# A change to a kernel

A Trainium2 kernel in raw Bass. Each change is traced through the code before it is run; then its result is given, and at the end why.

## The inputs

From the reference program:

~~~python
kernel_name = 'mk_gnn_resnorm_d4_gnn_r8_8d980d'
~~~

The reference program's inputs, by name, type and shape:

~~~text
x: float32 [6250, 128]
src: int32 [106250]
dst: int32 [106250]
edge_attr_128: float32 [106250, 128]
L0_gnn_Wq: float32 [128, 128]
L0_gnn_Wk: float32 [128, 128]
L0_gnn_Wv: float32 [128, 128]
L0_gnn_Wnode: float32 [128, 128]
L0_gnn_Wedge: float32 [8, 128]
L0_gnn_Wgate: float32 [8, 128]
L1_gnn_W: float32 [128, 128]
L1_gnn_att_src: float32 [4, 32]
L1_gnn_att_dst: float32 [4, 32]
L2_gnn_W_src: float32 [128, 128]
L2_gnn_W_dst: float32 [128, 128]
L2_gnn_att: float32 [4, 32]
L2_gnn_bias: float32 [128]
L2_gnn_bn_gamma: float32 [128]
L2_gnn_bn_beta: float32 [128]
L3_gnn_Wq: float32 [64, 128]
L3_gnn_bq: float32 [64]
L3_gnn_Wk: float32 [64, 128]
L3_gnn_bk: float32 [64]
L3_gnn_Wv: float32 [64, 128]
L3_gnn_bv: float32 [64]
~~~

## The kernel

This version passes the check below. Parts that the changes do not touch are left out, as marked.

~~~python
from contextlib import ExitStack
import concourse.bass as bass
from concourse import mybir
F32 = mybir.dt.float32
BF16 = mybir.dt.bfloat16
I32 = mybir.dt.int32
ALU = mybir.AluOpType
ACT = mybir.ActivationFunctionType
X_AXIS = mybir.AxisListType.X
P = 128
N = 6250
E = 106250
F = 128
# ... lines 14 to 17 left out
NG = T // GT
SLOTS = 8
RING = 8
BATCH = 2
QS = RING // BATCH
BJ = BATCH * SLOTS
# ... lines 24 to 31 left out
FIRST_AT = BJ
# ... lines 33 to 39 left out
ER = 10
# ... lines 41 to 49 left out
def build(nc, x, src, dst, edge_attr, w, out):
    ctx = ExitStack()
    with ctx:
        c = Core()
        c.nc = nc
        def sb(name, shape, dt=F32, where=ctx):
            return where.enter_context(nc.sbuf_tensor(name, shape, dt))
        def sem(name, where=ctx):
            return where.enter_context(nc.semaphore(name))
        c.sb, c.sem = sb, sem
        c.passed = sem("passed")
# ... lines 61 to 71 left out
        c.logit_d = dram("logit_d", [(CAP + RING) // BATCH, P, BJ * 4])
# ... lines 73 to 75 left out
        c.K = sb("K", [P, T, F])
        c.O = sb("O", [P, T * O_W])
        c.M = sb("M", [P, T, 8])
        c.S = sb("S", [P, T, 8])
        c.rs = sb("rs", [P, T, 8])
# ... lines 81 to 94 left out
        c.pass_sems = ([sem(f"rec{u}") for u in range(QS)], sem("batch"), sem("lg"), sem("ex"), sem("weighed"), sem("acc"), sem("taken"), sem("here"))
        c.project_sems = tuple(sem("p_" + n) for n in ("turned", "copied", "mm", "rows", "scat", "free", "summed", "rooted",
                                                         "closed", "staged"))
        c.y_out = sem("y_out")
# ... lines 99 to 102 left out
        edge_pass(c, "L0")
# ... lines 104 to 107 left out
        edge_pass(c, "L2")
        batch_statistics(c)
        project(c, 3)
        edge_pass(c, "L3a")
# ... lines 112 to 114 left out
def constants(c):
    nc = c.nc
    iota_done, made = c.sem("iota_done"), c.sem("const_made")
    with nc.Block() as block:
# ... lines 119 to 125 left out
        def _(dve):
# ... lines 127 to 134 left out
            nc.vector.tensor_reduce(c.valid[96:P, 0:1], c.ident[96:P, 0:LAST], X_AXIS, ALU.add)
# ... lines 136 to 144 left out
def prepare(c):
    nc, w, sem = c.nc, c.w, c.sem
    with ExitStack() as local:
        sb = lambda n, s, d=F32: c.sb(n, s, d, local)
        ps = lambda n, s: local.enter_context(nc.psum_tensor(n, s, F32))
# ... lines 150 to 157 left out
        pT = [ps(f"pT{i}", [P, 4, P]) for i in range(3)]
        pO = [ps(f"pO{i}", [P, ER, 16]) for i in range(2)]
        w_in, w_ready, w_t = sem("eg_w_in"), sem("eg_w_ready"), sem("eg_w_t")
        feat_in = [sem(f"feat_in{i}") for i in range(FS)]
        tr_done, tr_copied, mm_done, res_done = sem("eg_tr"), sem("eg_copied"), sem("eg_mm"), sem("eg_res")
        res_out = [sem(f"res_out{i}") for i in range(2)]
        heads_out, heads_in, pads = sem("heads_out"), sem("heads_in"), sem("pads")
        wins, gwins, zero_done = sem("wins"), sem("gwins"), sem("zero_done")
# ... lines 166 to 174 left out
        node_done, blk_done, rows_used = sem("node_done"), sem("blk_done"), sem("rows_used")
        rows_in = [sem(f"rows_in{i}") for i in range(2)]
# ... lines 177 to 187 left out
        kflat = c.K[:].rearrange("p t f -> p (t f)")
# ... lines 189 to 198 left out
        small = ps("small", [P, 512])
        pn, pt, pj, pcum = small[:, 0:T], small[0:T, 64:64 + P], small[:, 256:256 + 2 * T], small[:, 400:400 + QS]
        pc = [ps(f"pc{i}", [P, 512]) for i in range(2)]
        mats, shifted, hot_done, counted, counts_got, rank_done = (
            sem(n) for n in ("so_mats", "so_shift", "so_hot", "so_counted", "so_got", "so_rank"))
        order_out, order_in, ids_done, x_in = sem("order_out"), sem("order_in"), sem("ids_done"), sem("x_in")
        LW = LIST_W
# ... lines 206 to 211 left out
        item = sb("item", [P, LW])
# ... lines 213 to 219 left out
        nb_f = sb("nb", [1, 1])
        nb_i = sb("nbi", [1, 1], I32)
        before = sb("before", [P, P])
# ... lines 223 to 225 left out
        tr, dj_done, bcast, meta_done, meta_out, rows_done, rows_sum = (
            sem(n) for n in ("il_tr", "il_dj", "il_bc", "il_meta", "il_out", "il_rows", "il_rsum"))
# ... lines 228 to 234 left out
        mrow_in = [sem(f"ir_meta{h}") for h in range(2)]
        off_done, rec_done = sem("ir_off"), sem("ir_rec")
        win_in = [sem(f"ir_win{h}") for h in range(2)]
        rec_out = [sem(f"ir_out{h}") for h in range(2)]
# ... lines 239 to 241 left out
        with nc.Block() as block:
            @block.sync
            def _(sp):
# ... lines 245 to 262 left out
                at = n_win = 0
                def gate_windows(steps, end):
                    for par in range(2):
                        sp.wait_ge(res_out[par], res_count(steps, par))
                    sp.dma_start(c.gate_win[at:end, :], bass.AP(c.edge_gate.tensor, 16 * at, [[16, end - at], [1, 16 * SLOTS]])).then_inc(gwins, 16)
                    return end
                for i in range(2, ESTEPS):
# ... lines 270 to 273 left out
                    if done >= WIN_EVERY and done % WIN_EVERY == 0:
                        at = gate_windows(done, done * P * ER - SLOTS)
# ... lines 276 to 363 left out
            def _(pool):
# ... lines 365 to 367 left out
                nc.gpsimd.iota(item[:], pattern=[[1, LW]], base=0, channel_multiplier=LW, **io).then_inc(node_done, 1)
# ... lines 369 to 397 left out
                nb = body_count(c, pool)
# ... lines 399 to 415 left out
                with pool.Fori(0, nb) as b:
                    windows(b, 1)
                    with pool.If(b < nb - 1):
                        bring(b + 1, 0)
                    put(b, 0)
                    with pool.If(b < nb - 1):
# ... lines 422 to 424 left out
                for h in range(2):
                    pool.wait_ge(rec_out[h], nb * 16)
# ... lines 427 to 429 left out
            def _(dve):
# ... lines 431 to 449 left out
                def find_row(g):
# ... lines 451 to 453 left out
                    v.tensor_reduce(cnt[:], less[:], X_AXIS, ALU.add)
# ... lines 455 to 458 left out
                def find_in_row(g):
# ... lines 460 to 463 left out
                    v.tensor_reduce(cnt[:], less[:, :, 0:BLK], X_AXIS, ALU.add)
# ... lines 465 to 497 left out
                v.tensor_reduce(rank[:], incl.rearrange("p (b t) -> p t b", t=T), X_AXIS, ALU.add)
# ... lines 499 to 507 left out
                v.tensor_reduce(jmax[:, 0:1], pt, X_AXIS, ALU.max)
# ... lines 509 to 524 left out
                ib = item[:].unsqueeze(2).to_broadcast([P, LW, T])
# ... lines 526 to 532 left out
                v.tensor_reduce(tile_of[:], past, X_AXIS, ALU.add)
# ... lines 534 to 538 left out
                v.tensor_reduce(base[:], past, X_AXIS, ALU.add)
                v.tensor_reduce(jm[:], begun, X_AXIS, ALU.add)
                dve.drain()
                v.tensor_tensor(s0[:], item[:], base[:], ALU.subtract)
# ... lines 543 to 556 left out
                for u in range(QS):
                    last = v.tensor_tensor_scan(cum[:, :, u], pair[:, :, u], zw[:, 0:LW // RING], 0.0, ALU.add, ALU.add)
                last.then_inc(rows_done, 1)
# ... lines 560 to 567 left out
                nb = body_count(c, dve)
# ... lines 569 to 580 left out
                def record(b, h, again):
# ... lines 582 to 585 left out
                    for q in range(h * (QS // 2), (h + 1) * (QS // 2)):
                        two = slice(q * BATCH, (q + 1) * BATCH)
                        v.tensor_copy(rec[:, q, 0:BJ], win[:, two, :].rearrange("p i j -> p (i j)"))
# ... lines 589 to 597 left out
                with dve.If(nb > 1):
                    offsets(1, 0)
                record(0, 1, False)
                with dve.Fori(1, nb) as b:
                    offsets(b, 1)
                    record(b, 0, True)
                    with dve.If(b < nb - 1):
# ... lines 605 to 609 left out
    both = eng.value_load(word, min_val=0, max_val=TILE_BASE * (T - 1) + T - 1)
# ... lines 611 to 620 left out
def load_weights(c):
    nc, w = c.nc, c.w
    c.wt = c.sb("wt", [P, WT_W])
    c.att2 = c.sb("att2", [P, F])
    c.att2_relu = c.sb("att2_relu", [P, F])
# ... lines 626 to 629 left out
    w_in, turned = c.sem("w_in"), c.sem("w_turned")
    with ExitStack() as local:
        raw = c.sb("raw", [P, 6, F], F32, local)
        att1 = c.sb("att1", [P, 2, F], F32, local)
        tmp = c.sb("w_tmp", [P, 4, F], F32, local)
        dots = c.sb("w_dots", [P, 4, 4], F32, local)
        pw = local.enter_context(nc.psum_tensor("pw", [P, 8, F], F32))
        with nc.Block() as block:
            @block.sync
            def _(sp):
# ... lines 640 to 643 left out
                sp.dma_start(c.wt[:, SRC2:SRC2 + F], w["L2_gnn_W_src"]).then_inc(w_in, 16)
                sp.dma_start(c.wt[:, DST2:DST2 + F], w["L2_gnn_W_dst"]).then_inc(w_in, 16)
# ... lines 646 to 648 left out
                for to, of in ((att1[:, 0, :], flat(w["L1_gnn_att_src"])), (att1[:, 1, :], flat(w["L1_gnn_att_dst"])),
# ... lines 650 to 652 left out
                    sp.dma_start(to, of.to_broadcast(list(to.shape))).then_inc(w_in, 16)
# ... lines 654 to 662 left out
            def _(dve):
                v = nc.vector
                dve.wait_ge(turned, 1)
                v.tensor_copy(c.wt[:, 0:5 * F].rearrange("p (a f) -> p a f", f=F), pw[:, 0:5, :])
                v.tensor_copy(c.wt[:, KQ3:KQ3 + F], pw[:, 5, :])
                v.tensor_scalar(c.att2_relu[:], c.att2[:], 0.8, None, ALU.mult)
                v.tensor_tensor(tmp[:, 0:2, :], pw[:, 4, :].unsqueeze(1).to_broadcast([P, 2, F]), att1[:], ALU.mult)
                v.tensor_tensor(tmp[:, 2, :], c.wt[:, SRC2:SRC2 + F], c.att2[:], ALU.mult)
                v.tensor_tensor(tmp[:, 3, :], c.wt[:, DST2:DST2 + F], c.att2[:], ALU.mult)
                dve.drain()
                v.tensor_reduce(dots[:].rearrange("p a h -> p (a h)"), tmp[:].rearrange("p a (h d) -> p (a h) d", h=4), X_AXIS, ALU.add)
                dve.drain()
                v.tensor_copy(c.wt[:, W1 + F:W1 + F + 8], dots[:, 0:2, :].rearrange("p a h -> p (a h)"))
                v.tensor_scalar(c.wt[:, SRC2 + F:SRC2 + F + 4], dots[:, 2, :], 0.2, None, ALU.mult)
                v.tensor_scalar(c.wt[:, DST2 + F:DST2 + F + 4], dots[:, 3, :], 0.2, None, ALU.mult)
def project(c, layer):
    nc = c.nc
    last = layer == 5
    R = 0 if last else TABLE_W[layer]
# ... lines 682 to 686 left out
    with ExitStack() as local:
        sb = lambda n, s, d=F32: c.sb(tag + n, s, d, local)
        ps = lambda n, s: local.enter_context(nc.psum_tensor(tag + n, s, F32))
        xg = sb("xg", [P, GT, F])
        xT = sb("xT", [P, 2, F])
        st = None if last else sb("st", [P, GT, R])
# ... lines 693 to 696 left out
        pX = [ps(f"pX{i}", [P, 512]) for i in range(2)]
        pW = [ps(f"pW{i}", [P, 512]) for i in range(BANKS)]
        turned, copied, mm_done, rows_done, scat, stage_free, summed, rooted, closed, staged = c.project_sems
        first = layer == 0
        with nc.Block() as block:
            @block.gpsimd
            def _(pool):
                if last:
# ... lines 705 to 712 left out
                with pool.Fori(0, NG) as g:
                    G = g + NG * layer
                    nc.gpsimd.tensor_copy(c.id_st[:], c.ids[:, bass.ds(g * GT, GT)])
                    pool.drain()
                    for k in range(GT):
                        pool.wait_ge(rows_done, G * GT + (k + 2))
# ... lines 719 to 721 left out
                    pool.wait_ge(scat, (G + 1) * (16 * GT))
                    pool.sem_inc(stage_free, 1)
            if products:
                @block.tensor
                def _(pe):
                    def turn(G, k):
                        if k == 0:
                            pe.wait_ge(staged, G + 1)
                        if k >= 2:
                            pe.wait_ge(copied, G * GT + (k - 1))
# ... lines 732 to 734 left out
                    with pe.Fori(0, NG) as g:
                        G = g + NG * layer
                        turn(G, 0)
                        for k in range(GT):
                            if k + 1 < GT:
                                turn(G, k + 1)
                            pe.wait_ge(copied, G * GT + (k + 1))
                            pe.wait_ge(rows_done, G * GT + (1 + max(0, k - BANKS + 1)))
                            nc.tensor.matmul(pW[k % BANKS][:, 0:width], xT[:, k % 2, :], c.wt[:, col:col + width],
                                             start=True, stop=True).then_inc(mm_done, 1)
            if products or closes:
                @block.scalar
                def _(act):
# ... lines 748 to 754 left out
                    def tiles(g, a, b):
                        G = g + NG * layer
# ... lines 757 to 763 left out
                        for k in range(a, b):
                            act.wait_ge(turned, G * GT + (k + 1))
                            if k >= 2:
                                act.wait_ge(mm_done, G * GT + k)
# ... lines 768 to 775 left out
            def _(dve):
# ... lines 777 to 783 left out
                def at(a, t, n, n0=0):
                    return a[:, bass.ds(t, 1), n0:n0 + n].rearrange("p a f -> p (a f)")
                def wide(a):
                    return a[:].unsqueeze(2).to_broadcast([P, GT, F])
                def close_sums(g):
                    x = group(c.X, g)
                    if layer == 4:
# ... lines 791 to 796 left out
                        v.tensor_reduce(var[:], tmp[:], X_AXIS, ALU.add).then_inc(summed, 1)
# ... lines 798 to 807 left out
                    if layer == 3:
                        v.tensor_tensor(tmp[:], group(c.K, g), over_tiles(c.gamma[:], [P, GT, F]), ALU.mult)
# ... lines 810 to 827 left out
                    v.tensor_reduce(mean[:], x, X_AXIS, ALU.add)
# ... lines 829 to 835 left out
                    v.tensor_reduce(var[:], tmp[:], X_AXIS, ALU.add).then_inc(summed, 1)
# ... lines 837 to 848 left out
                def rows(g):
                    G = g + NG * layer
                    if last:
                        return
                    dve.wait_ge(stage_free, G + 1)
                    held(c, dve)
                    for k in range(GT):
                        t = g * GT + k
                        here = at(c.K, t, F)
                        if products:
                            dve.wait_ge(mm_done, G * GT + (k + 2))
# ... lines 860 to 864 left out
                        elif layer in (1, 2):
# ... lines 866 to 868 left out
                            v.tensor_copy(at(c.adst, t, 4), W[:, width - 4:width])
                            v.tensor_copy(at(c.S, t, 4), W[:, F:F + 4])
                            v.tensor_copy(at(O4, t, F + 4).rearrange("p (h d) -> p h d", h=4)[:, :, 0:F // 4],
                                          W[:, 0:F].rearrange("p (h d) -> p h d", h=4))
                        elif layer == 3:
                            v.tensor_tensor(st[:, k, 0:64], W[:, 0:64], c.bkq[:, 0:64], ALU.add)
                            v.tensor_tensor(here[:, 0:64], W[:, 64:F], c.bkq[:, 64:F], ALU.add)
                            v.tensor_copy(st[:, k, 64:R], at(c.X, t, F))
                        else:
                            v.tensor_copy(st[:, k, 0:F], at(c.X, t, F))
                            v.tensor_copy(st[:, k, F:F + 1], c.g[:, bass.ds(t, 1)])
                        dve.drain().then_inc(rows_done, 1)
                    if layer in (1, 2):
# ... lines 882 to 885 left out
                        if layer == 2:
                            z = tmp[:].rearrange("p t (h d) -> p (t h) d", h=4)
                            v.tensor_tensor(z, o[:, :, 0:F // 4], group(c.K, g).rearrange("p t (h d) -> p (t h) d", h=4), ALU.add)
                            dve.drain()
                            v.scalar_tensor_tensor(tmp[:], tmp[:], 0.0, over_tiles(c.att2_relu[:], [P, GT, F]), ALU.max, ALU.mult)
                            dve.drain()
                            v.tensor_reduce(recip[:], z, X_AXIS, ALU.add)
# ... lines 893 to 914 left out
def node_product(c):
    nc = c.nc
    with ExitStack() as local:
        ps = lambda n, s: local.enter_context(nc.psum_tensor(n, s, F32))
        og = c.sb("og", [P, 2, GT, F], F32, local)
        oT = c.sb("oT", [P, 2, F], F32, local)
        pX = [ps(f"cX{i}", [P, 512]) for i in range(2)]
        pW = [ps(f"cW{i}", [P, 4, P]) for i in range(4)]
        staged, turned, copied, mm_done, taken, used = (c.sem("c0_" + n) for n in ("staged", "turned", "copied", "mm", "taken", "used"))
        H, D = 8, F // 8
        with nc.Block() as block:
            @block.vector
            def _(dve):
                v = nc.vector
                o = sums_view(c, H).rearrange("p t (h d) -> p (t h) d", h=H)
                r = c.rs[:].rearrange("p t h -> p (t h)")
# ... lines 931 to 951 left out
            def _(pe):
# ... lines 953 to 959 left out
                for n in range(T):
# ... lines 961 to 966 left out
                    nc.tensor.matmul(pW[half % 4][:, n % GT % 4, :], oT[:, n % 2, :], c.wt[:, NODE0:NODE0 + F],
# ... lines 968 to 975 left out
def batch_statistics(c):
    nc = c.nc
    full = [P, T, F]
    with ExitStack() as local:
        mean = c.sb("mean", [P, F], F32, local)
        sd = c.sb("sd", [P, F], F32, local)
        pm = local.enter_context(nc.psum_tensor("pm", [P, F], F32))
        pv = local.enter_context(nc.psum_tensor("pv", [P, F], F32))
        rows_done, summed, centred, squared, var_sum, rooted = (
            c.sem("c2_" + n) for n in ("rows", "sum", "cen", "sq", "var", "root"))
        cuts = [0, 16, 32, T]
        with nc.Block() as block:
            @block.vector
            def _(dve):
                v = nc.vector
                H, D = 4, F // 4
                o = sums_view(c, H).rearrange("p t (h d) -> p (t h) d", h=H)
                r = c.rs[:].rearrange("p t h -> p (t h)")[:, 0:T * H]
                v.tensor_scalar(r, o[:, :, D], 1e-30, None, ALU.max)
                dve.drain()
                v.reciprocal(r, r)
                dve.drain()
                for a, b in zip(cuts, cuts[1:]):
                    k = c.K[:, a:b, :]
                    v.tensor_tensor(k.rearrange("p t (h d) -> p (t h) d", h=H), o[:, a * H:b * H, 0:D],
                                    r[:, a * H:b * H].unsqueeze(2).to_broadcast([P, (b - a) * H, D]), ALU.mult)
                    dve.drain()
                    v.tensor_tensor(k, k, over_tiles(c.bias[:], [P, b - a, F]), ALU.add).then_inc(rows_done, 1)
                dve.wait_ge(summed, 1)
                v.tensor_scalar(mean[:], pm[:], 1.0 / N, None, ALU.mult)
                dve.drain()
                for a, b in zip(cuts, cuts[1:]):
                    v.tensor_tensor(c.K[:, a:b, :], c.K[:, a:b, :], over_tiles(mean[:], [P, b - a, F]), ALU.subtract).then_inc(centred, 1)
                dve.wait_ge(rooted, 1)
                v.reciprocal(sd[:], sd[:])
                dve.drain()
                v.tensor_tensor(c.gamma[:], sd[:], c.gamma[:], ALU.mult)
            @block.tensor
            def _(pe):
                def sum_nodes(to, rows, ready, done):
                    for n, (a, b) in enumerate(zip(cuts, cuts[1:])):
                        pe.wait_ge(ready, n + 1)
                        for t in range(a, b):
                            mm = nc.tensor.matmul(to[:], (c.valid if t == T - 1 else c.ones)[:], rows[:, t, :],
                                                  start=t == 0, stop=t == T - 1)
                    mm.then_inc(done, 1)
                sum_nodes(pm, c.K, rows_done, summed)
                sum_nodes(pv, flat_rows(c), squared, var_sum)
            @block.scalar
            def _(act):
                sq = flat_rows(c)
                for n, (a, b) in enumerate(zip(cuts, cuts[1:])):
                    act.wait_ge(centred, n + 1)
                    nc.scalar.activation(sq[:, a:b, :], c.K[:, a:b, :], ACT.Square).then_inc(squared, 1)
                act.wait_ge(var_sum, 1)
                nc.scalar.activation(sd[:], pv[:], ACT.Sqrt, bias=c.eps[:], scale=1.0 / N).then_inc(rooted, 1)
HEADS = {"L0": 8, "L1": 4, "L2": 4, "L3a": 4, "L3c": 1}
TABLE = {"L0": 0, "L1": 1, "L2": 2, "L3a": 3, "L3c": 4}
PASSES = ["L0", "L1", "L2", "L3a", "L3c"]
def sums_view(c, H, more=0):
    w = F + H + more
    return c.O[:, 0:T * w].rearrange("p (t w) -> p t w", w=w)
def edge_pass(c, kind):
    nc = c.nc
    H, tab = HEADS[kind], c.tab[TABLE[kind]]
    R = TABLE_W[TABLE[kind]]
    D = F // H
    tag = kind + "_"
    grand = kind == "L3a"
    rows_at = 64 if grand else F if kind == "L0" else 0
    W = 4 * F if grand else F + H + (kind == "L3c")
    C = 5 if kind == "L3c" else H
    with ExitStack() as local:
        sb = lambda n, s, d=F32: c.sb(tag + n, s, d, local)
        meta = sb("meta", [1, QS, BATCH * 4], I32)
        rec = sb("rec", [P, QS, REC], I32)
        got = sb("got", [P, QS, BJ, R])
        gate = sb("gate", [P, QS, BJ, 16]) if kind == "L0" else None
        raw = sb("raw", [P, QS, BJ, 4]) if kind in ("L3a", "L3c") else None
# ... lines 1055 to 1063 stand in the diff
        A = sb("A", [P, W]) if grand else None
        collapse = sb("col", [P, W]) if grand else None
        rS = sb("rS", [P, H])
        acc = [local.enter_context(nc.psum_tensor(tag + f"acc{i}", [P, 512], F32)) for i in range(BATCH)]
        got_in = [c.sem(tag + f"got{q}") for q in range(QS)]
        raw_out = [c.sem(tag + f"ro{q}") for q in range(QS)] if kind == "L3a" else None
        raw_in = [c.sem(tag + f"ri{q}") for q in range(QS)] if kind == "L3c" else None
        raw_done = c.sem(tag + "rd") if kind == "L3a" else None
        z_done, relu_done = (c.sem(tag + "z"), c.sem(tag + "relu")) if kind == "L2" else (None, None)
        rec_in, batch_done, lg_done, ex_done, w_done, acc_done, taken, here = c.pass_sems
        n_pass = PASSES.index(kind)
        maskf = rec[:].bitcast(F32)
        O = flat_rows(c) if grand else sums_view(c, H, 1 if kind == "L3c" else 0)
        last_meta = sb("last_meta", [1, 2, BATCH * 4], I32)
        on_act = 2 if grand else 0
        act_w_done = c.sem(tag + "aw") if grand else None
        m0 = 4 if kind == "L3c" else 0
        with nc.Block() as block:
            @block.gpsimd
            def _(pool):
                nc.gpsimd.memset(got[:, QS // 2:QS, :, :], 0.0)
            @block.vector
# ... lines 1086 to 1091 stand in the diff
                    v.memset(c.O[:], 0.0)
                if kind not in ("L1", "L2"):
                    v.memset(c.M[:, :, m0:m0 + H], LOWEST)
                if grand:
                    v.memset(c.S[:], 0.0)
                    v.memset(A[:], 0.0)
        with nc.Block() as block:
            @block.sync
            def _(sp):
                nb = body_count(c, sp)
                def fill(b, q):
                    s = b * QS + q
                    sp.wait_ge(batch_done, (b + nb * n_pass) * QS + (q + 1))
                    if grand:
                        held(c, sp)
                        sp.wait_ge(act_w_done, b * RING + (q + 1) * BATCH)
                    sp.dma_start(meta[:, q, :], c.meta_d[bass.ds(s, 1), :]).then_inc(rec_in[q], 16)
                    sp.dma_start(rec[:, q, :], c.rec_d[bass.ds(s, 1), :, :].rearrange("o p c -> (o p) c")).then_inc(rec_in[q], 16)
                    if kind == "L3c":
                        sp.dma_start(raw[:, q, :, :].rearrange("p j h -> p (j h)"),
                                     c.logit_d[bass.ds(s, 1), :, :].rearrange("o p c -> (o p) c")).then_inc(raw_in[q], 16)
                def arrived(b, q):
                    sp.wait_ge(rec_in[q], (b + nb * n_pass) * 32 + 32)
                    held(c, sp)
                    gathers = sp.value_load(meta[0:1, q, 3:4], min_val=1, max_val=CAP * SLOTS)
                    sp.wait_ge(got_in[q], (gathers + (b + 1) * BATCH) * 16 if kind == "L0" else gathers * 16)
                    sp.sem_inc(here, 1)
                for q in range(QS):
                    fill(0, q)
                with sp.Fori(0, nb) as b:
                    for q in range(QS):
                        arrived(b, q)
                        if q >= 1:
                            with sp.If(b < nb - 1):
                                fill(b + 1, q - 1)
                        else:
                            with sp.If(b > 0):
                                fill(b, QS - 1)
            @block.gpsimd
            def _(pool):
                nb = body_count(c, pool)
                with pool.Fori(0, nb) as b:
                    for q in range(QS):
                        pool.wait_ge(rec_in[q], (b + nb * n_pass) * 32 + 32)
                        held(c, pool)
                        for i in range(BATCH):
                            used = pool.value_load(meta[0:1, q, 4 * i + 1:4 * i + 2], min_val=0, max_val=SLOTS)
                            if kind == "L0":
                                pool.indirect_dma_start(out=gate[:, q, i * SLOTS:(i + 1) * SLOTS, :].rearrange("p j h -> p (j h)"),
                                                        out_offset=None, in_=c.gate_win,
                                                        in_offset=bass.IndirectOffsetOnAxis(ap=rec[:, q, FIRST_AT + i:FIRST_AT + i + 1], axis=0)
                                                        ).then_inc(got_in[q], 16)
                            for j in range(i * SLOTS, (i + 1) * SLOTS):
                                with pool.If(used > j - i * SLOTS):
                                    pool.indirect_dma_start(out=got[:, q, j, :], out_offset=None, in_=tab,
                                                            in_offset=bass.IndirectOffsetOnAxis(ap=rec[:, q, j:j + 1], axis=0)).then_inc(got_in[q], 16)
            @block.scalar
            def _(act):
                nb = body_count(c, act)
                if kind == "L3a":
                    act.sem_inc(act_w_done, RING)
                    for q in range(QS):
                        act.sem_inc(raw_out[q], 16)
                with act.Fori(0, nb) as b:
                    for q in range(QS):
                        if kind == "L2":
                            act.wait_ge(z_done, b * QS + (q + 1))
                            nc.scalar.activation(prod[:], prod[:], ACT.Relu).then_inc(relu_done, 1)
                        if kind == "L3a":
                            act.wait_ge(raw_done, b * QS + (q + 1))
# ... lines 1162 to 1170 stand in the diff
                                for j in range(SLOTS):
# ... lines 1172 to 1178 stand in the diff
                        act.wait_ge(raw_out[q], nb * 16 + 16)
                    held(c, act)
            @block.tensor
            def _(pe):
                if n_pass == 0:
                    pe.sem_inc(acc_done, RING)
                nb = body_count(c, pe)
                with pe.Fori(0, nb) as b:
                    for u in range(RING):
                        pe.wait_ge(taken, (b + nb * n_pass) * RING + (u + 1))
                        pe.wait_ge(w_done, (b + nb * n_pass) * RING + (u + 1))
                        if grand:
                            pe.wait_ge(act_w_done, b * RING + (RING + u + 1))
                        for j in range(SLOTS):
                            mm = nc.tensor.matmul(acc[u % BATCH][:, 0:W], c.ident[:], wrow[:, u % BATCH, j, :],
                                                  start=(j == 0), stop=(j == SLOTS - 1))
                        mm.then_inc(acc_done, 1)
            @block.vector
            def _(dve):
                v = nc.vector
                if n_pass == 0:
                    dve.sem_inc(batch_done, QS)
                    dve.sem_inc(taken, BATCH)
                nb = body_count(c, dve)
                tiles = {}
                def at(a, q, i, n, n0=0):
                    return a[:, bass.ds(tiles[q][i], 1), n0:n0 + n].rearrange("p a f -> p (a f)")
                def over(ap, n=SLOTS):
                    return ap.unsqueeze(1).to_broadcast([ap.shape[0], n, ap.shape[1]])
                def item(i):
                    return slice(i * SLOTS, (i + 1) * SLOTS)
                def arrive(b, q):
                    dve.wait_ge(rec_in[q], (b + nb * n_pass) * 32 + 32)
                    if kind == "L3c":
                        dve.wait_ge(raw_in[q], b * 16 + 16)
                    if kind == "L3a":
                        dve.wait_ge(raw_out[q], b * 16 + 16)
# ... lines 1216 to 1229 stand in the diff
                        v.tensor_scalar(l, l, 5.0, -5.0, ALU.min, ALU.max)
                        dve.drain()
                        v.tensor_tensor(l, l, gate[:, q, :, 0:8], ALU.add)
                        dve.drain()
                        v.scalar_tensor_tensor(l, l, L0_SCALE, wide, ALU.mult, ALU.add)
                    elif kind == "L1":
                        for i in range(BATCH):
                            v.tensor_tensor(lg[:, q, item(i), :], G[:, item(i), F:F + 4], over(at(c.adst, q, i, 4)), ALU.add)
                        dve.drain()
                        v.scalar_tensor_tensor(l, l, 0.2, l, ALU.mult, ALU.max)
                        dve.drain()
# ... lines 1241 to 1247 stand in the diff
                        v.tensor_reduce(l, prod[:].rearrange("p j (h d) -> p j h d", h=H), X_AXIS, ALU.add)
                        v.tensor_tensor(wt[:], wt[:], wide, ALU.add)
# ... lines 1250 to 1257 stand in the diff
                        v.scalar_tensor_tensor(raw[:, q, :, :], l, 0.25, wide, ALU.mult, ALU.add)
                        dve.drain().then_inc(raw_done, 1)
                        l = raw[:, q, :, :]
                    else:
                        for i in range(BATCH):
                            v.tensor_tensor(lg[:, q, item(i), 0:4], raw[:, q, item(i), :], over(at(c.M, q, i, 4)), ALU.subtract)
                            v.scalar_tensor_tensor(lg[:, q, item(i), 4], G[:, item(i), F], c.g[:, bass.ds(tiles[q][i], 1)],
                                                   mask[:, item(i)], ALU.add, ALU.add)
                    dve.drain()
                    v.tensor_reduce(mx[:], l.rearrange("p (i j) h -> p i h j", i=BATCH), X_AXIS, ALU.max)
                    dve.drain()
                    for i in range(BATCH):
                        M = at(c.M, q, i, H, m0)
                        v.tensor_tensor(mnew[:, i, :], M, mx[:, i, :], ALU.max)
                        dve.drain()
                        v.tensor_tensor(lg[:, q, BJ + i, m0:m0 + H], M, mnew[:, i, :], ALU.subtract)
                        last = v.tensor_tensor(lg[:, q, item(i), m0:m0 + H], l[:, item(i), :], over(mnew[:, i, :]), ALU.subtract)
                        if i == BATCH - 1:
                            last.then_inc(lg_done, 1)
                        dve.drain()
                        v.tensor_copy(M, mnew[:, i, :])
                        if i < BATCH - 1:
                            dve.drain()
# ... lines 1281 to 1315 stand in the diff
                    else:
                        parts = to.rearrange("p j (h d) -> p j h d", h=H)
                        a = wt[:, item(i), :] if kind == "L0" else ei
                        v.tensor_copy(parts[:, :, :, D], ei)
                        v.tensor_tensor(parts[:, :, :, 0:D], x.rearrange("p j (h d) -> p j h d", h=H),
                                        a.unsqueeze(3).to_broadcast([P, SLOTS, H, D]), ALU.mult).then_inc(w_done, 1)
# ... lines 1322 to 1328 stand in the diff
                    elif kind == "L3c":
                        o, n = at(O, q, i, W).unsqueeze(1), W
                    else:
                        o, n = at(O, q, i, W).rearrange("p (h d) -> p h d", h=H), D + 1
                    v.tensor_tensor(o, o, corr.unsqueeze(2).to_broadcast([P, H, n]), ALU.mult)
                    dve.drain()
                    if grand:
                        v.reciprocal(rS[:], rS[:])
                    dve.wait_ge(acc_done, (b + nb * n_pass) * RING + (RING + q * BATCH + i + 1))
                    v.tensor_tensor(o, o, acc[i][:, 0:W].rearrange("p (h d) -> p h d", h=H), ALU.add).then_inc(taken, 1)
                    if i == 0 or grand:
                        dve.drain()
                    if grand and after is None:
                        mean_of_heads(q, i)
                    elif grand:
                        with dve.If(tiles[q][i] < after):
                            mean_of_heads(q, i)
                def mean_of_heads(q, i):
                    v.tensor_tensor(collapse[:].rearrange("p (h f) -> p h f", h=H), A[:].rearrange("p (h d) -> p h d", h=H),
                                    rS[:].unsqueeze(2).to_broadcast([P, H, F]), ALU.mult)
                    v.tensor_copy(at(c.rs, q, i, H), rS[:])
                    dve.drain()
# ... lines 1351 to 1358 stand in the diff
                    weigh(b, q, 0)
                    if q >= 1:
                        add_up(b, q - 1, 1, tiles[q][0])
                    elif again:
                        add_up(b - 1, QS - 1, 1, tiles[0][0])
                    weigh(b, q, 1)
                    release()
                def old_tiles():
                    for n in range(2):
                        tiles[QS - 2 + n] = two_tiles(c, dve, last_meta[0:1, n, 7:8])
                def body(b, again):
                    for q in range(QS):
                        arrive(b, q)
                        if q >= QS - 2:
                            v.tensor_copy(last_meta[:, q - QS + 2, :], meta[:, q, :])
                        if kind == "L2":
                            add_rows(b, q)
                        if q >= 1:
                            finish(b, q - 1, again)
                            logits(b, q)
                            add_up(b, q - 1, 0, tiles[q - 1][1])
                        else:
                            if again:
                                held(c, dve)
                                old_tiles()
                                finish(b - 1, QS - 1)
                            logits(b, q)
                            if again:
                                add_up(b - 1, QS - 1, 0, tiles[QS - 1][1])
                body(0, False)
                with dve.Fori(1, nb) as b:
                    body(b, True)
                old_tiles()
                finish(nb - 1, QS - 1)
                add_up(nb - 1, QS - 1, 0)
                add_up(nb - 1, QS - 1, 1)
_INS = ("x", "src", "dst", "edge_attr_128")
def kernel(**inputs):
    import numpy as np
    import concourse.bacc as bacc
    from concourse.bass_utils import run_bass_kernel_spmd
    nc = bacc.Bacc("TRN2", target_bir_lowering=False, num_devices=1)
    arrays, aps = {}, {}
    for name in inputs:
        a = np.ascontiguousarray(inputs[name])
        arrays["in_" + name] = a
        aps[name] = nc.dram_tensor("in_" + name, a.shape, mybir.dt.from_np(a.dtype), kind="ExternalInput").ap()
    out = nc.dram_tensor("out_x", (N, F), F32, kind="ExternalOutput").ap()
    weights = {name: ap for name, ap in aps.items() if name not in _INS}
    build(nc, aps["x"], aps["src"], aps["dst"], aps["edge_attr_128"], weights, out)
    return run_bass_kernel_spmd(nc, [arrays], core_ids=[0]).results[0]["out_x"]
~~~

## The check

Each version is built for the chip and then run in the instruction-level simulator with its race detector on. The run must end, and the outputs must be finite and agree with the reference within bounds. A version can fail by a data race, a semaphore race, a deadlock, NaN or inf, wrong values, a read of memory that it has not written, or a refusal by the build. The simulator fills memory that was never written with NaN and refuses most reads of bytes that still belong to an earlier tile.

## Change 1, to the kernel above

~~~diff
--- before.py
+++ after.py
@@ -1055,9 +1055,17 @@
         prod = sb("prod", [P, BJ, 64 if grand else F]) if kind in ("L0", "L2", "L3a") else None
         wrow = sb("wrow", [P, BATCH, SLOTS, W])
         lg = sb("lg", [P, QS, BJ + BATCH, C])
-        ex = sb("ex", [P, QS, BJ + BATCH, C])
-        wt = sb("w", [P, BJ, max(H, 4)])
-        watt = sb("watt", [P, BJ])
+        ps = lambda n, s: local.enter_context(nc.psum_tensor(tag + n, s, F32))
+        ex_banks = ps("ex", [P, 2, 512])
+        small = ps("small", [P, 512])
+        ex = ex_banks[:, :, 0:(BJ + BATCH) * C].rearrange("p q (j h) -> p q j h", h=C)
+        wt = small[:, 256:256 + BJ * H].rearrange("p (j h) -> p j h", h=H) if kind == "L0" else sb("w", [P, BJ, max(H, 4)])
+        watt = small[:, 496:496 + BJ]
+        watt_s = sb("watt_s", [P, BJ])
+        kp = small[:, 0:BATCH * F].rearrange("p (i f) -> p i f", f=F)
+        ex_act = sb("exa", [P, QS, BJ, C]) if grand else None
+        ex_copied = c.sem(tag + "exc") if grand else None
+        attp = small[:, 256:256 + F]
         mx = sb("mx", [P, BATCH, H])
         mnew = sb("mnew", [P, BATCH, H])
         psum_s = sb("ps", [P, BATCH, H])
@@ -1086,6 +1094,8 @@
             def _(dve):
                 v = nc.vector
                 v.memset(got[:, 0:QS // 2, :, :], 0.0)
+                if kind == "L2":
+                    v.tensor_copy(attp[:], c.att2_relu[:])
                 if kind == "L3c":
                     v.memset(lg[:], 0.0)
                 if kind in ("L0", "L3c"):
@@ -1162,9 +1172,10 @@
                             act.dma_start(c.logit_d[bass.ds(b * QS + q, 1), :, :].rearrange("o p c -> (o p) c"),
                                           raw[:, q, :, :].rearrange("p j h -> p (j h)")).then_inc(raw_out[q], 16)
                         act.wait_ge(lg_done, (b + nb * n_pass) * QS + (q + 1))
-                        nc.scalar.activation(ex[:, q, :, :], lg[:, q, :, :], ACT.Exp).then_inc(ex_done, 1)
+                        nc.scalar.activation(ex[:, q % 2, :, :], lg[:, q, :, :], ACT.Exp).then_inc(ex_done, 1)
                         if grand:
-                            act.wait_ge(ex_done, (b + nb * n_pass) * QS + (q + 1))
+                            nc.scalar.activation(ex_act[:, q, :, :], lg[:, q, 0:BJ, :], ACT.Exp).then_inc(ex_copied, 1)
+                            act.wait_ge(ex_copied, b * QS + (q + 1))
                             for i in range(BATCH):
                                 act.wait_ge(taken, (b + nb * n_pass) * RING + (i + 1 + q * BATCH))
                                 held(c, act)
@@ -1172,7 +1183,7 @@
                                     for h in range(H - on_act, H):
                                         at_j = i * SLOTS + j
                                         done = nc.scalar.mul(wrow[:, i, j, h * F:(h + 1) * F], got[:, q, at_j, rows_at:rows_at + F],
-                                                             ex[:, q, at_j, h:h + 1])
+                                                             ex_act[:, q, at_j, h:h + 1])
                                 done.then_inc(act_w_done, 1)
                 if kind == "L3a":
                     for q in range(QS):
@@ -1216,14 +1227,19 @@
                     held(c, dve)
                     tiles[q] = two_tiles(c, dve, meta[0:1, q, 7:8])
                     dve.wait_ge(here, (b + nb * n_pass) * QS + (q + 1))
+                def keys(q, n):
+                    for i in range(BATCH):
+                        v.tensor_copy(kp[:, i, 0:n], at(c.K, q, i, n))
+                    dve.drain()
                 def logits(b, q):
                     l = lg[:, q, 0:BJ, m0:m0 + H]
                     mask = maskf[:, q, MASK_AT:MASK_AT + BJ]
                     wide = mask.unsqueeze(2).to_broadcast([P, BJ, H])
                     G = got[:, q, :, :]
                     if kind == "L0":
+                        keys(q, F)
                         for i in range(BATCH):
-                            v.tensor_tensor(prod[:, item(i), :], G[:, item(i), 0:F], over(at(c.K, q, i, F)), ALU.mult)
+                            v.tensor_tensor(prod[:, item(i), :], G[:, item(i), 0:F], over(kp[:, i, :]), ALU.mult)
                         dve.drain()
                         v.tensor_reduce(l, prod[:].rearrange("p j (h d) -> p j h d", h=H), X_AXIS, ALU.add)
                         dve.drain()
@@ -1241,7 +1257,7 @@
                         v.tensor_tensor(l, l, wide, ALU.add)
                     elif kind == "L2":
                         dve.wait_ge(relu_done, b * QS + (q + 1))
-                        v.tensor_tensor(prod[:], prod[:], over(c.att2_relu[:], BJ), ALU.mult)
+                        v.tensor_tensor(prod[:], prod[:], over(attp[:], BJ), ALU.mult)
                         for i in range(BATCH):
                             v.tensor_tensor(wt[:, item(i), :], G[:, item(i), F:F + 4], over(at(c.adst, q, i, 4)), ALU.add)
                         dve.drain()
@@ -1250,8 +1266,9 @@
                         dve.drain()
                         v.tensor_tensor(l, l, wt[:], ALU.add)
                     elif kind == "L3a":
+                        keys(q, 64)
                         for i in range(BATCH):
-                            v.tensor_tensor(prod[:, item(i), :], G[:, item(i), 0:64], over(at(c.K, q, i, 64)), ALU.mult)
+                            v.tensor_tensor(prod[:, item(i), :], G[:, item(i), 0:64], over(kp[:, i, 0:64]), ALU.mult)
                         dve.drain()
                         v.tensor_reduce(l, prod[:].rearrange("p j (h d) -> p j h d", h=H), X_AXIS, ALU.add)
                         dve.drain()
@@ -1281,35 +1298,35 @@
                 def weights(b, q):
                     dve.wait_ge(ex_done, (b + nb * n_pass) * QS + (q + 1))
                     held(c, dve)
-                    e = ex[:, q, 0:BJ, m0:m0 + H]
+                    e = ex[:, q % 2, 0:BJ, m0:m0 + H]
                     if kind == "L0":
                         v.tensor_tensor(wt[:], e, gate[:, q, :, 8:16], ALU.mult)
                         dve.drain()
                     if kind == "L3c":
                         for i in range(BATCH):
-                            v.tensor_tensor(wt[:, item(i), :], ex[:, q, item(i), 0:4], over(at(c.rs, q, i, 4)), ALU.mult)
-                        dve.drain()
-                        v.tensor_reduce(watt[:], wt[:], X_AXIS, ALU.add)
-                        dve.drain()
-                        v.tensor_tensor(watt[:], watt[:], ex[:, q, 0:BJ, 4], ALU.mult)
+                            v.tensor_tensor(wt[:, item(i), :], ex[:, q % 2, item(i), 0:4], over(at(c.rs, q, i, 4)), ALU.mult)
+                        dve.drain()
+                        v.tensor_reduce(watt_s[:], wt[:], X_AXIS, ALU.add)
+                        dve.drain()
+                        v.tensor_tensor(watt[:], watt_s[:], ex[:, q % 2, 0:BJ, 4], ALU.mult)
                         dve.drain()
                     if grand:
                         v.tensor_reduce(psum_s[:], e.rearrange("p (i j) h -> p i h j", i=BATCH), X_AXIS, ALU.add)
                 def weigh(b, q, i):
                     x = got[:, q, item(i), rows_at:rows_at + F]
                     to = wrow[:, i, :, :]
-                    ei = ex[:, q, item(i), m0:m0 + H]
+                    ei = ex[:, q % 2, item(i), m0:m0 + H]
                     if grand:
                         n = H - on_act
                         v.tensor_tensor(to[:, :, 0:n * F].rearrange("p j (h f) -> p j h f", h=n), x.unsqueeze(2).to_broadcast([P, SLOTS, n, F]),
                                         ei[:, :, 0:n].unsqueeze(3).to_broadcast([P, SLOTS, n, F]), ALU.mult).then_inc(w_done, 1)
                         s = at(c.S, q, i, H)
-                        v.tensor_tensor(s, s, ex[:, q, BJ + i, :], ALU.mult)
+                        v.tensor_tensor(s, s, ex[:, q % 2, BJ + i, :], ALU.mult)
                         dve.drain()
                         v.tensor_tensor(s, s, psum_s[:, i, :], ALU.add)
                         dve.drain()
                     elif kind == "L3c":
-                        v.tensor_copy(to[:, :, F], ex[:, q, item(i), 4])
+                        v.tensor_copy(to[:, :, F], ex[:, q % 2, item(i), 4])
                         v.tensor_copy(to[:, :, F + 1], watt[:, item(i)])
                         v.tensor_tensor(to[:, :, 0:F], x, watt[:, item(i)].unsqueeze(2).to_broadcast([P, SLOTS, F]),
                                         ALU.mult).then_inc(w_done, 1)
@@ -1322,7 +1339,7 @@
                 def release():
                     dve.drain().then_inc(batch_done, 1)
                 def add_up(b, q, i, after=None):
-                    corr = ex[:, q, BJ + i, m0:m0 + H]
+                    corr = ex[:, q % 2, BJ + i, m0:m0 + H]
                     if grand:
                         o, n = A[:].rearrange("p (h d) -> p h d", h=H), F
                         v.tensor_scalar(rS[:], at(c.S, q, i, H), 1e-16, float(H), ALU.add, ALU.mult)
@@ -1351,8 +1368,9 @@
                     v.tensor_reduce(at(O, q, i, F), collapse[:].rearrange("p (h f) -> p f h", h=H), X_AXIS, ALU.add)
                     dve.drain()
                 def add_rows(b, q):
+                    keys(q, F)
                     for i in range(BATCH):
-                        last = v.tensor_tensor(prod[:, item(i), :], got[:, q, item(i), 0:F], over(at(c.K, q, i, F)), ALU.add)
+                        last = v.tensor_tensor(prod[:, item(i), :], got[:, q, item(i), 0:F], over(kp[:, i, :]), ALU.add)
                     last.then_inc(z_done, 1)
                 def finish(b, q, again=True):
                     weights(b, q)
~~~

### Trace

1. Hunks in order.
- Buffers: `ex` leaves SBUF (four slots by `q`) for `ex_banks` `[P, 2, 512]` in PSUM. `small` is one more PSUM bank holding `kp` (0:256), `attp` (256:384), L0's `wt` (256:384) and `watt` (496:512). `watt_s` and, for L3a, `ex_act` are new in SBUF. Semaphore `ex_copied` is new.
- Init block: L2 copies `c.att2_relu` to `attp`.
- ACT: Exp goes to slot `q % 2`; L3a adds a second Exp into `ex_act` and waits on `ex_copied` in place of `ex_done`; the muls take `ex_act` as scale.
- DVE: `keys` copies K rows to `kp`; L0, L3a and `add_rows` read `kp`; L2 reads `attp`; `weights`, `weigh` and `add_up` use `q % 2`; L3c reduces into `watt_s`.

2. PSUM space and layout. `acc` is two tensors of 512 fp32, so two banks; `ex_banks` takes two and `small` one: 5 of 8. Everything else printed in PSUM belongs to a local stack of another function. The largest `ex` slot is L0: (16+2)*8 = 144 columns of 512. L3c has 18*5 = 90. Slot 0 and slot 1 therefore lie in separate banks. In `small`, L0 uses kp 0:256 and wt 256:384; L2 uses kp 0:256 and attp 256:384, its `wt` being SBUF; L3c uses 496:512 and an SBUF `wt`. `attp` and L0's `wt` overlap only across kinds, and each kind makes its own tensors. No overlap within a pass.

3. SBUF space. L3a loses `ex`, 4*18*4*4 = 1152 bytes, and `watt`, 64 bytes; it gains `ex_act`, 4*16*4*4 = 1024, and `watt_s`, 64. Other kinds shrink more clearly. No sum is needed.

4. Operand legality. The Trainium skill's PSUM page says a VectorE instruction may take at most one tensor input from PSUM, the second reading as zeros. Each changed instruction in turn:
- L0 `prod` = G (SBUF) * kp (PSUM).
- L2 `prod` * attp: one PSUM input.
- L0 `wt` = e (PSUM) * gate (SBUF).
- L0 `weigh` = x (SBUF) * wt (PSUM); `ei` goes through a one-input copy.
- L1 and L2 `weigh` = x * ei: one.
- L3c `wt` = ex * c.rs: one. `watt` = `watt_s` (SBUF) * ex (PSUM): one, and this is what `watt_s` is for. `to` = x * watt: one.
- L3a `s` * ex: one; `psum_s`, despite its name, is made by `sb`.
- `add_up`: o (SBUF) * corr; then o + acc: one each.
All PSUM writes are fp32, which the page allows for ScalarE and VectorE. GpSimd and the DMAs name none of `kp`, `ex`, `wt`, `watt` or `attp`. The ACT scale `ex_act[:, q, at_j, h:h+1]` is an SBUF `[P,1]`.

5. Question: is a two-deep `ex` enough, where four slots stood? DVE trips, b = 0:
- q=0: `logits(0)` raises `lg_done`; ACT writes bank 0.
- q=1: `finish(0)` waits `ex_done` >= 1, reads bank 0 in `weigh(0,0)` and `weigh(0,1)`; `logits(1)`; ACT writes bank 1; DVE meanwhile does `add_up(0,0)`, reading bank 0.
- q=2: `finish(1)` waits for 2, reads bank 1, and inside it `add_up(0,1)` reads bank 0 for the last time, followed by `dve.drain()`. Then `weigh(1,1)`, `release`'s drain, and `logits(2)` with several drains before `last.then_inc(lg_done, 1)`. Only then does ACT write bank 0. DVE next does `add_up(1,0)` on bank 1.
- q=3: the same with banks swapped.
Middle trip, b = 1, q=0: `finish(0, 3)` reads bank 1 and `add_up(0,2,1)` reads bank 0; `logits(1,0)` then lets ACT write bank 0 while `add_up(0,3,0)` reads bank 1. QS = 4 is even, so parity continues over the back edge. At q=1, `finish(1,0)` runs `add_up(0,3,1)` on bank 1 before `logits(1,1)` releases ACT to bank 1.
Tail: `finish(nb-1,3)` does `add_up(2,1)` on bank 0, then both `add_up` calls on bank 1, with ACT finished.
The DVE never touches the bank that ACT is writing, since its last read of the old batch there is drained before `lg_done` is raised for the new one, and its first read of the new one follows the `ex_done` wait. Two slots are exactly enough, and no PSUM collision arises.

6. Are all bytes of `ex` defined? Exp reads the whole `lg[:, q]`. For L0 to L3a, C = H and columns 0:BJ and BJ+i are filled before `lg_done`. For L3c, `v.memset(lg[:], 0.0)` covers the rest.

7. L3a's second Exp reads `lg` after `ex_done` has already been raised. Could `logits(b+1, q)` overwrite `lg[:, q]` under it? DVE reaches that only after `weights(b, q+1)`, which waits for the next `ex_done`. ACT raises that one only after `act.wait_ge(ex_copied, b * QS + (q + 1))`. The read has completed by then. Values: first trip waits 1, 2, 3, 4, and b=1 waits 5; one increment each from the same engine, in a semaphore local to the pass and starting at 0. The wait also orders `ex_act` before the muls that use it.

8. `ex_act[:, q]` reuse: the next write is four batches later. The muls of (b, q) end in `act_w_done`, which PE awaits before `acc_done`, which DVE awaits in `add_up` before later `lg_done` values. Ordered.

9. `keys`. It writes `kp[:, i, 0:n]` from `at(c.K, q, i, n)`, needing `tiles[q]`, set in `arrive` before either caller. `dve.drain()` stands between the copies and the readers, which matters because the VectorE page says in-order execution alone does not make a read after write safe. Is the previous reader out of the way? L0 and L3a drain after the product; L2's `add_rows` has no drain of its own, but `finish` and `logits` drain many times before the next `keys`. L3a uses 64 columns on both sides. Shapes `[P,128]` and `[P,64]` match `over(...)`.

10. `attp` is written in the init block from `c.att2_relu`, made in an earlier function; its reader is in the following Block, after `relu_done`. The pass already relies on that boundary for `got`, half of which Pool fills. Nothing else in L2 writes columns 256:384, and no TensorE output names `small`.

11. L0 `wt`: written in `weights`, drained, read in both `weigh` calls; the next write comes after `release`'s drain. L3c: `watt_s` reduce, drain, `watt` multiply, drain, then readers. Closed by those drains.

12. Values and names. Both Exps read the same `lg`, so numerator and denominator agree. `ps` is defined before use, and tag-prefixed names `ex`, `small`, `exa`, `exc`, `watt_s` are distinct from the printed names. One more semaphore is added to the printed ones; any on left-out lines cannot be counted.

13. Weighing. No fault was found. The riskiest access is ACT's write of `ex[:, q % 2]` against `add_up(q-2, 1)`'s read of `corr`; the drain after that multiply and the later `last.then_inc(lg_done, 1)` close it. The residual doubt is builder acceptance of the PSUM views and the unprinted lines. The forecast is a pass.

Verdict before the run: it passes the check (chance of passing: 87 in 100).

### Result

The version passed the check. It also gave the right result on a Trainium2 chip.

## Why change 1 passed

A near version failed with a data race:

~~~text
PsumBankConflict: PSUM bank conflict (core 0): DVE READ(L0_ex) and the earlier Activation WRITE(L0_ex) both use PSUM bank 0, partitions 0-31, and nothing orders them: the earlier instruction is Activation instruction #561 and engine DVE is only synchronized with Activation instructions through #560.
Prior Instruction I-6137 : ACT Activation wait:S[lg]>=R[Activation_tmp_6134] out=[dt.float32@L0_ex_set+256:[[1024, 128], [1, 144]]] in=[dt.float32@L0_lg_set+144:[[576, 128], [1, 144]], 0, 1, 0] func=ActivationFunctionType.Exp  update:S[ex]++1
[cut]
~~~

From that version to this one (the hunks that bear on the fault; 5 others are left out):

~~~diff
--- before.py
+++ after.py
@@ -1057,13 +1057,14 @@
         lg = sb("lg", [P, QS, BJ + BATCH, C])
         ps = lambda n, s: local.enter_context(nc.psum_tensor(tag + n, s, F32))
-        ex_banks = ps("ex", [P, QS, 256])
+        ex_banks = ps("ex", [P, 2, 512])
+        small = ps("small", [P, 512])
         ex = ex_banks[:, :, 0:(BJ + BATCH) * C].rearrange("p q (j h) -> p q j h", h=C)
-        wt = ps("w", [P, BJ, max(H, 4)]) if kind == "L0" else sb("w", [P, BJ, max(H, 4)])
-        watt = ps("watt", [P, BJ])
+        wt = small[:, 256:256 + BJ * H].rearrange("p (j h) -> p j h", h=H) if kind == "L0" else sb("w", [P, BJ, max(H, 4)])
+        watt = small[:, 496:496 + BJ]
         watt_s = sb("watt_s", [P, BJ])
-        kp = ps("kp", [P, BATCH, F]) if kind in ("L0", "L2", "L3a") else None
-        ex_act = sb("exa", [P, BJ, C]) if grand else None
+        kp = small[:, 0:BATCH * F].rearrange("p (i f) -> p i f", f=F)
+        ex_act = sb("exa", [P, QS, BJ, C]) if grand else None
         ex_copied = c.sem(tag + "exc") if grand else None
-        attp = ps("attp", [P, F]) if kind == "L2" else None
+        attp = small[:, 256:256 + F]
         mx = sb("mx", [P, BATCH, H])
         mnew = sb("mnew", [P, BATCH, H])
@@ -1172,7 +1173,7 @@
                                           raw[:, q, :, :].rearrange("p j h -> p (j h)")).then_inc(raw_out[q], 16)
                         act.wait_ge(lg_done, (b + nb * n_pass) * QS + (q + 1))
-                        nc.scalar.activation(ex[:, q, :, :], lg[:, q, :, :], ACT.Exp).then_inc(ex_done, 1)
+                        nc.scalar.activation(ex[:, q % 2, :, :], lg[:, q, :, :], ACT.Exp).then_inc(ex_done, 1)
                         if grand:
-                            nc.scalar.activation(ex_act[:], lg[:, q, 0:BJ, :], ACT.Exp).then_inc(ex_copied, 1)
+                            nc.scalar.activation(ex_act[:, q, :, :], lg[:, q, 0:BJ, :], ACT.Exp).then_inc(ex_copied, 1)
                             act.wait_ge(ex_copied, b * QS + (q + 1))
                             for i in range(BATCH):
@@ -1339,5 +1340,5 @@
                     dve.drain().then_inc(batch_done, 1)
                 def add_up(b, q, i, after=None):
-                    corr = ex[:, q, BJ + i, m0:m0 + H]
+                    corr = ex[:, q % 2, BJ + i, m0:m0 + H]
                     if grand:
                         o, n = A[:].rearrange("p (h d) -> p h d", h=H), F
~~~

The easiest break is `logits(b, q)` raising `lg_done` just before `add_up(b, q - 1, 0, ...)`. ACT may then run Exp for batch q while DVE still reads batch q-1's `corr`, and nothing orders the two. The skill's PSUM page decides it: ScalarE and VectorE must not access one bank and quadrant at once, even at disjoint columns.

The near version had `ps("ex", [P, QS, 256])`, so two slots filled each 512-column bank. Its message shows the Exp writing at `+256` with 144 columns (18*8): slot 1, still bank 0. The unordered DVE READ of `L0_ex` is likely `add_up`'s `corr` in slot 0; the cut message does not name that instruction.

`ps("ex", [P, 2, 512])` with `q % 2` gives neighbouring batches different banks. The cost is reuse after two batches. That is ordered: the last read of batch q-2 is the `add_up` with i = 1 for that batch, called inside `finish(b, q - 1, again)`, followed by `dve.drain()`, and `logits(b, q)` raises `lg_done` only afterwards. QS = 4 is even, so the parity holds across the loop edge.

`kp`, `attp`, L0's `wt` and `watt` share the bank of `small`, which only DVE touches.

The trace in hindsight. The forecast was right. Step 5 decided it, with step 2's separate banks: it placed ACT's write of one bank beside `add_up`'s read of the other. Step 13 ranks the reuse against `add_up(q-2, 1)` as riskiest; the near run instead showed the neighbouring batch, which step 5 had covered.

Step 4 is false in "Each changed instruction in turn": `add_rows`'s `got` + `kp`, L3a's G * `kp` and L3a's x * `ei` are missing. Each has one PSUM input, so its conclusion stands.

Step 12's semaphore count leaned on left-out lines. The pass settles step 13's doubt about the builder accepting the PSUM views.

To carry over. When a ring shared by ScalarE and VectorE moves from SBUF to PSUM, map each slot to its 2 KiB bank and check which slots are live together, then recheck reuse order if the slot count shrinks.
